# A change to a kernel

A Trainium2 kernel in Tile for eight cores. Each change is traced through the code before it is run; then its result is given, and at the end why.

## The inputs

From the reference program:

~~~python
kernel_name = 'mk_xattn_ffn_d1_seqx_r4_b8bc81'
~~~

The reference program's inputs, by name, type and shape, before any split over the cores:

~~~text
x: bfloat16 [8, 112, 1024]
ctx_4096: bfloat16 [8, 375, 1024]
L0_xattn_Wq: bfloat16 [1024, 4096]
L0_xattn_Wk: bfloat16 [1024, 512]
L0_xattn_Wv: bfloat16 [1024, 512]
L0_xattn_Wo: bfloat16 [4096, 1024]
L0_ffn_gate_w: bfloat16 [1024, 8]
L0_ffn_up_w: bfloat16 [1024, 2048]
L0_ffn_down_w: bfloat16 [2048, 1024]
L0_ffn_fc1_w: bfloat16 [1024, 512]
L0_ffn_fc2_w: bfloat16 [512, 1024]
L0_ffn_expert_w: bfloat16 [512, 512]
L0_ffn_ln_gamma: bfloat16 [1024]
L0_ffn_ln_beta: bfloat16 [1024]
~~~

## The kernel

This version passes the check below.

~~~python
import contextlib
import ml_dtypes
import numpy as np
import concourse.bass as bass
import concourse.tile as tile
from concourse import mybir
from concourse.libnrt import (
    PhysicalAddress,
    TRN2_NUM_CORES_PER_NODE,
    get_dma_mask_from_physical,
    logical_to_physical_core_id,
)
from concourse.kernels.custom_comms.operand import DstId, remote_transfer
BF = mybir.dt.bfloat16
F32 = mybir.dt.float32
ACTF = mybir.ActivationFunctionType
ALU = mybir.AluOpType
AX = mybir.AxisListType
D = 1024
NT = 112
NC_ = 375
KV = NT + NC_
KVP = 512
H2 = NT // 2
EPS = 1e-5
CN = (128, 128, 119, NT)
CS = (0, 128, 256, NC_)
def input_shard_spec():
    pair = ("core_a", "core_b")
    return {
        "x": (pair, None, None),
        "ctx_4096": (pair, None, None),
        "L0_xattn_Wq": (None, "hbm"),
        "L0_xattn_Wk": (None, "hbm"),
        "L0_xattn_Wv": (None, "hbm"),
        "L0_xattn_Wo": ("hbm", None),
    }
def _arm_info(arm):
    rank = arm.logical % 8
    first = arm.logical - rank
    phys = [
        logical_to_physical_core_id(
            (first + r) % TRN2_NUM_CORES_PER_NODE, arm.node_id_4, trn_type="TRN2"
        )
        for r in range(8)
    ]
    return rank, phys
def _engines(ps, pd, n=16):
    mask = get_dma_mask_from_physical(ps, pd)
    mine = [e for e in range(16) if mask >> e & 1][:n]
    return sum(1 << e for e in mine), len(mine)
def kernel(tc, ins, outs):
    nc = tc.nc
    x_in, ctx_in = ins["x"], ins["ctx_4096"]
    wq_in, wk_in, wv_in, wo_in = (ins["L0_xattn_" + n] for n in ("Wq", "Wk", "Wv", "Wo"))
    f = {n: ins["L0_ffn_" + n] for n in ("gate_w", "up_w", "down_w", "fc1_w", "fc2_w", "expert_w", "ln_gamma", "ln_beta")}
    out = outs[0]
    ET = mybir.EngineType
    ident_d = nc.inline_tensor(np.eye(128).astype(ml_dtypes.bfloat16), name="ident_table")
    nc.scalar.preload_act_table_set("natural_log_exp_and_others")
    with (
        tc.sbuf_pool(name="w", bufs=1) as wp,
        tc.sbuf_pool(name="work", bufs=2) as sp,
        tc.psum_pool(name="psc", bufs=2) as p_sc,
        tc.psum_pool(name="pav", bufs=2) as p_av,
        tc.psum_pool(name="psum", bufs=1) as p_sum,
        tc.psum_pool(name="pmm", bufs=3) as p_mm,
        tc.tile_pool(name="dram", bufs=1, space=bass.MemoryType.DRAM) as dp,
    ):
        def pers(name, shape, dt=BF, tag=None):
            return wp.tile(shape, dt, name=name, tag=tag or name)
        ident = pers("ident", [128, 128])
        ones = pers("ones", [128, 128])
        onesm = pers("onesm", [128, 128])
        xin = pers("xin", [NT, 2, D])
        craw = [[pers(f"craw0{c}", [128, D], tag=f"CR{c}")[0:CN[c]] for c in range(3)], []]
        wkv = pers("wkv", [128, 2, 8, 256], tag="WKV")
        wk, wv = wkv[:, 0], wkv[:, 1]
        wq = [pers("wq0", [128, 8, 1024], tag="W1"), pers("wq1", [128, 8, 1024], tag="W2")]
        wo = [pers("wo0", [128, 16, 512]), pers("wo1", [128, 16, 512])]
        up = [pers("up0", [128, 8, 1024]), pers("up1", [128, 8, 1024])]
        hTb = [pers("hT0", [128, 8, KVP], tag="HT0"), pers("hT1", [128, 8, NC_])]
        hT = [[h[:, :, CS[c]:CS[c] + CN[c]] for c in range(3)] for h in hTb]
        xT = pers("xT", [128, 8, 2, NT])
        q0 = pers("q0", [128, 2, 8, NT])
        q1 = pers("q1", [128, 2, 2, 8, H2])
        kT = [pers("kT_0", [128, 2, KV]), pers("kT_1", [128, 2, KV])]
        v = [pers("v_0", [128, 4, 256]), pers("v_1", [128, 4, 256])]
        a0 = pers("a0", [128, 16, NT])
        a1 = [pers("a1p", [128, 16, H2]), pers("a1o", [128, 16, H2])]
        part = [pers(f"part{t}", [128, 8, H2]) for t in range(2)]
        recv = [pers(f"recv{t}", [128, 8, H2]) for t in range(2)]
        own0 = pers("own0", [128, 8, H2], F32)
        rng = pers("rng", [1, 2, 8], F32)
        gamma = pers("gamma", [H2, D])
        beta = pers("beta", [H2, D])
        epst = pers("epst", [128, 1], F32)
        gate = pers("gate", [128, 8, 8])
        exw = pers("exw", [128, 4, 512])
        HALVES, WHOLE = [slice(0, 512), slice(512, D)], [slice(0, D)]
        groups = [(0, 0, H2, WHOLE), (1, 0, H2, HALVES)]
        gath = [[dp.tile([8, g[2], p.stop - p.start], BF, name=f"gath{i}{j}") for j, p in enumerate(g[3])]
                for i, g in enumerate(groups)]
        dma = nc.sync.dma_start
        wkr = wk_in.rearrange("(k p) n -> p k n", p=128)
        adma = nc.scalar.dma_start
        adma(out=craw[0][0], in_=ctx_in[0, 0:CN[0], :])
        adma(out=ident[:], in_=ident_d[:])
        adma(out=craw[0][1], in_=ctx_in[0, 128:128 + CN[1], :])
        adma(out=wk, in_=wkr)
        pid = nc.sync.partition_id()
        pid_a = nc.scalar.partition_id()
        own = (pid & 1) * H2
        oth = H2 - own
        dma(out=xin[0:H2], in_=x_in[:, bass.ds(oth, H2), :].rearrange("b s d -> s b d"))
        dma(out=xin[H2:NT], in_=x_in[:, bass.ds(own, H2), :].rearrange("b s d -> s b d"))
        dma(out=craw[0][2], in_=ctx_in[0, 256:256 + CN[2], :])
        dma(out=wv, in_=wv_in.rearrange("(k p) n -> p k n", p=128))
        wqv = wq_in.rearrange("(k p) n -> p k n", p=128)
        for i in range(4):
            dma(out=wq[0][:, :, i * 256:(i + 1) * 256], in_=wqv[:, :, i * 256:(i + 1) * 256])
        nc.gpsimd.memset(epst[:], EPS)
        nc.gpsimd.memset(ones[:], 1.0)
        nc.gpsimd.memset(onesm[:], 1.0 / D)
        mm = nc.tensor.matmul
        def rstd_of(mv, n):
            rstd = sp.tile([n, 1], F32, name="rstd", tag="rstd")
            nc.scalar.activation(rstd[:], mv[:, 1:2], ACTF.Ln, bias=epst[0:n], scale=1.0)
            nc.scalar.activation(rstd[:], rstd[:], ACTF.Exp, scale=-0.5)
            return rstd
        def aggr(st, n):
            mv = sp.tile([n, 2], F32, name="mv", tag="mv")
            nc.vector.bn_aggr(mv[:], st[:].rearrange("p a b -> p (a b)"))
            return mv
        xn, ln1 = [], {}
        def ln1_stats(b):
            st = sp.tile([NT, 2, 6], F32, name="st", tag="bnst")
            for i in range(2):
                nc.vector.bn_stats(st[:, i, :], xin[:, b, i * 512:(i + 1) * 512])
            ln1[b] = aggr(st, NT)
        def ln1_norm(b):
            mv = ln1[b]
            rstd = rstd_of(mv, NT)
            t = sp.tile([NT, D], BF, name=f"xn{b}", tag="xn", bufs=3)
            nc.vector.tensor_scalar(t[:], xin[:, b, :], mv[:, 0:1], rstd[:], op0=ALU.subtract, op1=ALU.mult)
            xn.append(t)
        evac_turn = [0]
        early = [True]
        def evac(dst, src):
            evac_turn[0] ^= 1
            if evac_turn[0] or early[0]:
                nc.scalar.copy(dst, src)
            else:
                nc.vector.tensor_copy(dst, src)
        def ctx_transpose(b, c):
            def go():
                ps = p_mm.tile([128, 8, 128], BF, name="tps", tag="mm")
                n = CN[c]
                for k in range(8):
                    nc.tensor.transpose(ps[:, k, 0:n], craw[b][c][:, k * 128:(k + 1) * 128], ident[0:n, 0:n])
                if (b, c) in ((0, 0), (0, 1)):
                    nc.vector.tensor_copy(hT[b][c], ps[:, :, 0:n])
                else:
                    evac(hT[b][c], ps[:, :, 0:n])
            return go
        def x_transpose(b):
            def go():
                ps = p_mm.tile([128, 8, 128], BF, name="tps", tag="mm")
                for k in range(8):
                    nc.tensor.transpose(ps[:, k, 0:NT], xn[b][:, k * 128:(k + 1) * 128], ident[0:NT, 0:NT])
                nc.vector.tensor_copy(xT[:, :, b, :], ps[:, :, 0:NT])
            return go
        def k_ctx(b, c):
            def go():
                ps = p_mm.tile([128, 2, 128], F32, name="kps", tag="mm")
                n = CN[c]
                for h in range(2):
                    for k in range(8):
                        mm(ps[:, h, 0:n], wk[:, k, h * 128:(h + 1) * 128], hT[b][c][:, k, :], start=(k == 0), stop=(k == 7))
                evac(kT[b][:, :, c * 128:c * 128 + n], ps[:, :, 0:n])
            return go
        def k_x(h):
            def go():
                ps = p_mm.tile([128, 2, NT], F32, name="kxps", tag="mm")
                for k in range(8):
                    mm(ps[:].rearrange("p b n -> p (b n)"), wk[:, k, h * 128:(h + 1) * 128],
                       xT[:, k].rearrange("p b n -> p (b n)"), start=(k == 0), stop=(k == 7))
                nc.vector.tensor_copy(kT[0][:, h, NC_:KV], ps[:, 0, :])
                nc.scalar.copy(kT[1][:, h, NC_:KV], ps[:, 1, :])
            return go
        def v_proj(b, c):
            def go():
                ps = p_mm.tile([128, 512], F32, name="vps", tag="mm")
                n = CN[c]
                for k in range(8):
                    lhs = hT[b][c][:, k, :] if c < 3 else xT[:, k, b, :]
                    mm(ps[0:n, 0:256], lhs, wv[:, k, :], start=(k == 0), stop=(k == 7))
                evac(v[b][0:n, c, :], ps[0:n, 0:256])
            return go
        SC = float(1.0 / np.sqrt(128.0))
        def q_proj(kv, g):
            def go():
                ps = p_mm.tile([128, 2, 2, NT], F32, name="qps", tag="mm")
                for i in range(2):
                    for k in range(8):
                        mm(ps[:, i].rearrange("p b n -> p (b n)"), wq[kv][:, k, (g + i) * 128:(g + i + 1) * 128],
                           xT[:, k].rearrange("p b n -> p (b n)"), start=(k == 0), stop=(k == 7))
                nc.vector.tensor_scalar(q0[:, kv, g:g + 2, :], ps[:, :, 0, :], SC, None, op0=ALU.mult)
                nc.scalar.mul(
                    q1[:, kv, :, g:g + 2, :].rearrange("p t g n -> p g t n"),
                    ps[:, :, 1, :].rearrange("p g (t n) -> p g t n", t=2), SC)
            return go
        def q_early(g):
            def go():
                ps = p_mm.tile([128, 2, 168], F32, name="qps", tag="mm")
                for i in range(2):
                    for k in range(8):
                        mm(ps[:, i], wq[1][:, k, (g + i) * 128:(g + i + 1) * 128],
                           xT[:, k].rearrange("p b n -> p (b n)")[:, 0:168], start=(k == 0), stop=(k == 7))
                nc.vector.tensor_scalar(q0[:, 1, g:g + 2, :], ps[:, :, 0:NT], SC, None, op0=ALU.mult)
                nc.scalar.mul(q1[:, 1, 0, g:g + 2, :], ps[:, :, NT:168], SC)
            return go
        def q_late(g):
            def go():
                ps = p_mm.tile([128, 4, H2], F32, name="qps", tag="mm")
                for i in range(4):
                    for k in range(8):
                        mm(ps[:, i], wq[1][:, k, (g + i) * 128:(g + i + 1) * 128], xT[:, k, 1, H2:NT],
                           start=(k == 0), stop=(k == 7))
                nc.scalar.mul(q1[:, 1, 1, g:g + 4, :], ps[:], SC)
            return go
        GW = 4 * NT
        agroups = []
        for kv in range(2):
            for h in (0, 4):
                agroups.append((0, kv, q0[:, kv, h:h + 4, :].rearrange("p g n -> p (g n)"),
                                a0[:, kv * 8 + h:kv * 8 + h + 4, :].rearrange("p g n -> p (g n)")))
        for t in range(2):
            for kv in range(2):
                agroups.append((1, kv, q1[:, kv, t].rearrange("p g n -> p (g n)"),
                                a1[t][:, kv * 8:(kv + 1) * 8, :].rearrange("p g n -> p (g n)")))
        att = [{} for _ in agroups]
        def stage_s(g, c):
            b, kv, q, _ = agroups[g]
            A = att[g]
            n = CN[c]
            if c == 0:
                A["pT"] = sp.tile([128, 4, GW], BF, name="pT", tag="pT")
                A["acc"] = sp.tile([128, 512], BF, name="acc", tag="acc")
            ps = p_sc.tile([128, GW], F32, name="sps", tag="sc")
            mm(ps[0:n], kT[b][:, kv, CS[c]:CS[c] + n], q, start=True, stop=True)
            nc.scalar.activation(A["pT"][0:n, c, :], ps[0:n], ACTF.Exp)
            if c:
                acc = A["acc"][0:n, 0:GW]
                nc.vector.tensor_tensor(acc, A["pT"][0:n, 0, :] if c == 1 else acc, A["pT"][0:n, c, :], op=ALU.add)
        def stage_sum(g):
            A = att[g]
            ps = p_sum.tile([128, GW], F32, name="sumps", tag="sum")
            mm(ps[:], ones[:], A["acc"][:, 0:GW], start=True, stop=True)
            A["r"] = sp.tile([128, GW], F32, name="rsum", tag="rsum")
            nc.scalar.activation(A["r"][:], ps[:], ACTF.Ln)
            nc.scalar.activation(A["r"][:], A["r"][:], ACTF.Exp, scale=-1.0)
            nc.vector.tensor_reduce(rng[:, 0, g:g + 1], ps[0:1], axis=AX.X, op=ALU.max)
            nc.vector.tensor_reduce(rng[:, 1, g:g + 1], ps[0:1], axis=AX.X, op=ALU.min)
        def stage_v(g, c):
            b, kv, _, dst = agroups[g]
            A = att[g]
            n = CN[c]
            if c == 0:
                A["av"] = p_av.tile([128, GW], F32, name="avps", tag="av")
            mm(A["av"][:], v[b][0:n, c, kv * 128:(kv + 1) * 128], A["pT"][0:n, c, :], start=(c == 0), stop=(c == 3))
            if c == 3:
                nc.vector.tensor_tensor(dst, A["av"][:], A["r"][:], op=ALU.mult)
        BIG = 1e20
        def flag_of(b):
            sl = slice(4 * b, 4 * b + 4)
            ok = sp.tile([1, 4], F32, name="ok", tag="ok")
            bad = sp.tile([1, 1], mybir.dt.int32, name="bad", tag="bad")
            nc.vector.tensor_scalar(ok[:], rng[:, 0, sl], BIG, None, op0=ALU.is_le)
            nc.vector.scalar_tensor_tensor(ok[:], rng[:, 1, sl], 1.0 / BIG, ok[:], op0=ALU.is_ge, op1=ALU.mult)
            nc.vector.tensor_reduce(ok[:, 0:1], ok[:], axis=AX.X, op=ALU.min)
            nc.vector.tensor_scalar(bad[:], ok[:, 0:1], 0.5, None, op0=ALU.is_lt)
            return bad
        def again_if(b, bad):
            rv = nc.values_load(bad[0:1, 0:1], engines=(ET.PE, ET.Activation, ET.DVE), min_val=0, max_val=1)
            with tc.If(rv > 0):
                fb = sp.tile([128, 4, GW], BF, name="fb", tag="pT")
                flat = fb[:].rearrange("p a b -> p (a b)")
                pr, pt, dg = flat[:, 0:512], flat[:, 512:1024].rearrange("p (a b) -> p a b", a=4), flat[:, 1024:1152]
                nc.vector.memset(pr[:, KV:KVP], 0.0)
                m = NT
                for _, kv, q, dst in agroups[4 * b:4 * b + 4]:
                    for j in range(4):
                        ps = p_mm.tile([128, 512], F32, name="fps", tag="mm")
                        mm(ps[0:m, 0:KV], q[:, j * m:(j + 1) * m], kT[b][:, kv, :], start=True, stop=True)
                        st = sp.tile([128, 3], F32, name="fst3", tag="fst3")
                        nc.vector.tensor_reduce(st[0:m, 0:1], ps[0:m, 0:KV], axis=AX.X, op=ALU.max, negate=True)
                        nc.scalar.activation(pr[0:m, 0:KV], ps[0:m, 0:KV], ACTF.Exp, bias=st[0:m, 0:1], scale=1.0,
                                             accum_out=st[0:m, 1:2])
                        nc.vector.reciprocal(st[0:m, 2:3], st[0:m, 1:2])
                        nc.vector.tensor_scalar(dg[0:m, 0:m], ident[0:m, 0:m], st[0:m, 2:3], None, op0=ALU.mult)
                        ps = p_mm.tile([128, 4, 128], F32, name="fpt", tag="mm")
                        for c in range(4):
                            mm(ps[:, c, 0:m], pr[0:m, CS[c]:CS[c] + 128], dg[0:m, 0:m], start=True, stop=True)
                        nc.scalar.copy(pt[:, :, 0:m], ps[:, :, 0:m])
                        ps = p_mm.tile([128, 128], F32, name="fav", tag="mm")
                        for c in range(4):
                            n = CN[c]
                            mm(ps[:, 0:m], v[b][0:n, c, kv * 128:(kv + 1) * 128], pt[0:n, c, 0:m], start=(c == 0), stop=(c == 3))
                        nc.vector.tensor_copy(dst[:, j * m:(j + 1) * m], ps[:, 0:m])
        wo_t = {}
        def wo_both(c):
            def go():
                if c % 4 == 0:
                    wo_t[0] = p_mm.tile([128, 4, NT], F32, name="wops", tag="mm")
                ps = wo_t[0]
                for h in range(16):
                    mm(ps[:, c % 4, :], wo[c // 4][:, h, (c % 4) * 128:(c % 4 + 1) * 128], a0[:, h, :],
                       start=(h == 0), stop=False, skip_group_check=True)
                mm(ps[:, c % 4, H2:NT], xin[:, 0, c * 128:(c + 1) * 128], ident[0:NT, H2:NT],
                   start=False, stop=True, skip_group_check=True)
                if c % 4 == 3:
                    nc.vector.tensor_copy(part[0][:, c - 3:c + 1, :], ps[:, :, 0:H2])
                    nc.scalar.copy(own0[:, c - 3:c + 1, :], ps[:, :, H2:NT])
            return go
        def wo_peer(c):
            def go():
                if c == 0:
                    wo_t[1] = p_mm.tile([128, 8, H2], F32, name="wop", tag="mm")
                ps = wo_t[1]
                for h in range(16):
                    mm(ps[:, c, :], wo[c // 4][:, h, (c % 4) * 128:(c % 4 + 1) * 128], a1[0][:, h, :],
                       start=(h == 0), stop=(h == 15))
                if c == 7:
                    evac(part[1][:], ps[:])
            return go
        ffn = {0: {}, 1: {}}
        down = [None, None]
        def wo_own(c):
            def go():
                if c == 0:
                    wo_t[2] = p_mm.tile([128, 8, H2], F32, name="woo", tag="mm")
                ps = wo_t[2]
                for h in range(16):
                    mm(ps[:, c, :], wo[c // 4][:, h, (c % 4) * 128:(c % 4 + 1) * 128], a1[1][:, h, :],
                       start=(h == 0), stop=False)
                mm(ps[:, c, :], xin[:, 1, c * 128:(c + 1) * 128], ident[0:NT, H2:NT], start=False, stop=True)
                if c == 7:
                    S = ffn[1]
                    S["x2"] = sp.tile([128, 8, H2], BF, name="x2", tag="x2")
                    S["sq"] = sp.tile([128, 8, H2], BF, name="sq", tag="sq")
                    nc.vector.tensor_tensor(S["x2"][:], ps[:], recv[1][:], op=ALU.add)
                    nc.vector.tensor_tensor(S["sq"][:], S["x2"][:], S["x2"][:], op=ALU.mult)
            return go
        def x2_first():
            S = ffn[0]
            S["x2"] = sp.tile([128, 8, H2], BF, name="x2", tag="x2")
            S["sq"] = sp.tile([128, 8, H2], BF, name="sq", tag="sq")
            nc.gpsimd.tensor_tensor(S["x2"][:], own0[:], recv[0][:], op=ALU.add)
            nc.gpsimd.tensor_tensor(S["sq"][:], S["x2"][:], S["x2"][:], op=ALU.mult)
        def ln2(t):
            S = ffn[t]
            def go():
                ps = p_mm.tile([128, 2, H2], F32, name="lnps", tag="mm")
                for i, s in enumerate((S["x2"], S["sq"])):
                    for k in range(8):
                        mm(ps[:, i, :], onesm[:], s[:, k, :], start=(k == 0), stop=(k == 7))
                mean = sp.tile([128, H2], F32, name="mean", tag="mean")
                var = sp.tile([128, H2], F32, name="var", tag="var")
                yc = sp.tile([128, 8, H2], F32, name="yc", tag="yc", bufs=1)
                nc.vector.tensor_copy(mean[:], ps[:, 0, :])
                nc.vector.tensor_tensor(var[:], mean[:], mean[:], op=ALU.mult)
                nc.vector.tensor_tensor(var[:], ps[:, 1, :], var[:], op=ALU.subtract)
                nc.vector.tensor_scalar(var[:], var[:], 0.0, None, op0=ALU.max)
                nc.scalar.activation(var[:], var[:], ACTF.Ln, bias=epst[:], scale=1.0)
                nc.scalar.activation(var[:], var[:], ACTF.Exp, scale=-0.5)
                nc.vector.tensor_tensor(yc[:], S["x2"][:], mean[:].unsqueeze(1).to_broadcast([128, 8, H2]), op=ALU.subtract)
                S["yT"] = sp.tile([128, 8, H2], BF, name="yT", tag="yT")
                nc.vector.tensor_tensor(S["yT"][:], yc[:], var[:].unsqueeze(1).to_broadcast([128, 8, H2]), op=ALU.mult)
            return go
        tail = [{} for _ in groups]
        def x2_rows(gi):
            t, lo, n, _ = groups[gi]
            G = tail[gi]
            def unit(i):
                def go():
                    if i == 0:
                        G["xb"] = sp.tile([n, D], BF, name="xb", tag="xn", bufs=3)
                    ps = p_sum.tile([n, 512], F32, name="x2ps", tag="sum")
                    for c in range(4):
                        mm(ps[:, c * 128:(c + 1) * 128], ffn[t]["x2"][:, i * 4 + c, lo:lo + n], ident[:], start=True, stop=True)
                    nc.vector.tensor_tensor(G["xb"][:, HALVES[i]], ps[:], beta[0:n, HALVES[i]], op=ALU.add)
                return go
            return [unit(i) for i in range(2)]
        def ffn_units(t):
            S = ffn[t]
            def gate_u():
                ps = p_mm.tile([H2, 8], F32, name="gps", tag="mm")
                for k in range(8):
                    mm(ps[:], S["yT"][:, k, :], gate[:, k, :], start=(k == 0), stop=(k == 7))
                top = sp.tile([H2, 8], F32, name="top", tag="top")
                nc.vector.max(top[:], ps[:])
                rw = sp.tile([H2, 1], F32, name="rw", tag="rw")
                nc.vector.tensor_tensor(rw[:], top[:, 0:1], top[:, 1:2], op=ALU.add)
                dg = sp.tile([H2, H2], BF, name="rwd", tag="rwd")
                nc.vector.tensor_scalar(dg[:], ident[0:H2, 0:H2], rw[:], None, op0=ALU.mult)
                S["dg"] = dg
            def fc1_u():
                ps = p_mm.tile([128, 4, H2], F32, name="f1ps", tag="mm")
                for m in range(4):
                    for k in range(8):
                        mm(ps[:, m, :], fc1[:, k, m * 128:(m + 1) * 128], S["yT"][:, k, :], start=(k == 0), stop=(k == 7))
                z = sp.tile([128, 4, H2], BF, name="z", tag="z")
                nc.scalar.copy(z[:], ps[:])
                S["z"] = z
            hid = S["hid"] = sp.tile([128, 16, H2], BF, name="hid", tag="hid")
            def up_u(j):
                def go():
                    ps = p_mm.tile([128, 4, H2], F32, name="ups", tag="mm")
                    for m in range(4):
                        for k in range(8):
                            lo = (j % 2) * 512 + m * 128
                            mm(ps[:, m, :], up[j // 2][:, k, lo:lo + 128], S["yT"][:, k, :],
                               start=(k == 0), stop=(k == 7))
                    r = sp.tile([128, 4, H2], BF, name="relu", tag="relu")
                    nc.scalar.activation(r[:], ps[:], ACTF.Relu)
                    nc.vector.tensor_tensor(hid[:, j * 4:(j + 1) * 4, :], r[:], r[:], op=ALU.mult)
                return go
            def bc_u():
                ps = p_mm.tile([128, H2], F32, name="bcps", tag="mm")
                mm(ps[:], ones[0:H2, :], S["dg"][:], start=True, stop=True)
                bc = sp.tile([128, H2], F32, name="bc", tag="bc")
                nc.vector.tensor_copy(bc[:], ps[:])
                S["bc"] = bc
            def ex_u():
                ps = p_mm.tile([128, 4, H2], F32, name="exps", tag="mm")
                for m in range(4):
                    for k in range(4):
                        mm(ps[:, m, :], exw[:, k, m * 128:(m + 1) * 128], S["z"][:, k, :], start=(k == 0), stop=(k == 3))
                e = sp.tile([128, 4, H2], BF, name="ex", tag="ex")
                nc.vector.tensor_tensor(e[:], ps[:], S["bc"][:].unsqueeze(1).to_broadcast([128, 4, H2]), op=ALU.mult)
                S["ex"] = e
            return dict(gate=gate_u, fc1=fc1_u, up=[up_u(j) for j in range(4)], bc=bc_u, ex=ex_u)
        def tail_units(gi):
            t, lo, n, _ = groups[gi]
            S, G = ffn[t], tail[gi]
            last = gi == len(groups) - 1
            pool, tag = (p_sc, "sc") if gi == 0 else (p_av, "av")
            def down_u(c):
                def go():
                    q = c // 2
                    if c % 2 == 0:
                        G["dps"] = p_mm.tile([128, 2, n], F32, name="dps", tag="mm")
                    ps = G["dps"]
                    for i in range(16):
                        mm(ps[:, c % 2, :], down[c // 4][:, i, (c % 4) * 128:(c % 4 + 1) * 128], S["hid"][:, i, lo:lo + n],
                           start=(i == 0), stop=False)
                    for i in range(4):
                        mm(ps[:, c % 2, :], fc2[:, i, c * 128:(c + 1) * 128], S["ex"][:, i, lo:lo + n], start=False, stop=(i == 3))
                    if c % 2:
                        sT = sp.tile([128, 2, n], BF, name="sT", tag="sT", bufs=4)
                        if not last or c < 7:
                            nc.scalar.copy(sT[:], ps[:])
                        else:
                            nc.vector.tensor_copy(sT[:], ps[:])
                        G["sT", q] = sT
                return go
            def back_u(q):
                def go():
                    i = q // 2
                    if q == 0:
                        G["st"] = sp.tile([n, 4, 6], F32, name="fst", tag="fst")
                    if q % 2 == 0:
                        G["fin", i] = pool.tile([n, 512], F32, name="finps", tag=tag)
                    ps = G["fin", i]
                    c0 = (q % 2) * 256
                    for c in range(2):
                        mm(ps[:, c0 + c * 128:c0 + (c + 1) * 128], G["sT", q][:, c, :], ident[:], start=True, stop=True)
                    nc.vector.bn_stats(G["st"][:, q, :], ps[:, c0:c0 + 256])
                return go
            def fin_u():
                mv = aggr(G["st"], n)
                rstd = rstd_of(mv, n)
                nmr = sp.tile([n, 1], F32, name="nmr", tag="nmr")
                u = pers(f"u{gi}", [128, D], tag=f"CR{gi}")[0:n]
                r = G["res"] = sp.tile([n, D], BF, name="res", tag="res")
                for i, h in enumerate(HALVES):
                    if last and i == 0:
                        nc.vector.scalar_tensor_tensor(u[:, h], G["fin", i][:], mv[:, 0:1], gamma[0:n, h], op0=ALU.subtract, op1=ALU.mult)
                        nc.vector.scalar_tensor_tensor(nmr[:], mv[:, 0:1], -1.0, rstd[:], op0=ALU.mult, op1=ALU.mult)
                        continue
                    if i == 0:
                        nc.vector.scalar_tensor_tensor(nmr[:], mv[:, 0:1], -1.0, rstd[:], op0=ALU.mult, op1=ALU.mult)
                    nc.scalar.activation(u[:, h], G["fin", i][:], ACTF.Identity, bias=nmr[:], scale=rstd[:])
                for i, h in enumerate(HALVES):
                    e = nc.vector if last or i else nc.gpsimd
                    if last and i == 0:
                        e.tensor_scalar(u[:, h], u[:, h], rstd[:], None, op0=ALU.mult)
                    else:
                        e.tensor_tensor(u[:, h], u[:, h], gamma[0:n, h], op=ALU.mult)
                    e.tensor_tensor(r[:, h], u[:, h], G["xb"][:, h], op=ALU.add)
            return [down_u(c) for c in range(8)], [back_u(q) for q in range(4)], fin_u
        GROUPS = [list(range(8))]
        POOL = [mybir.EngineType.Pool]
        NARMS = 4 * TRN2_NUM_CORES_PER_NODE
        coll = contextlib.ExitStack()
        cc = []
        def open_collective():
            cc.append(coll.enter_context(tc.collective(
                replica_groups=GROUPS, shared_outs=[r[:] for r in recv] + [g[:] for gt in gath for g in gt], sems=6)))
        def send_peer(t):
            tcc = cc[0]
            for arm in tc.SwitchCoreId(POOL, n=NARMS):
                rank, phys = _arm_info(arm)
                pd = phys[rank ^ 1]
                mask, n = _engines(phys[rank], pd)
                pa = PhysicalAddress.from_phys(pd)
                tcc.remote_dma_fused([remote_transfer(
                    dst_ids=[DstId(rid=arm.pa.rid, pnc=pa.pnc)], dma_engine_mask=mask,
                    remote_sem=tcc.sems[t].sem, src=part[t][:].rearrange("p a b -> p (a b)"),
                    dst=recv[t][:].rearrange("p a b -> p (a b)"))])
                tcc.wait_inc(tcc.sems[t], n, acquire=[recv[t][:]])
        def send_out(gi):
            tcc = cc[0]
            t, lo, n, pieces = groups[gi]
            res = tail[gi]["res"]
            for arm in tc.SwitchCoreId(POOL, n=NARMS):
                rank, phys = _arm_info(arm)
                for i, p in enumerate(pieces):
                    sem = tcc.sems[2 + gi + i]
                    if rank == 0:
                        total = sum(_engines(phys[r], phys[0])[1] for r in range(1, 8))
                        tcc.wait_inc(sem, total, acquire=[gath[gi][i][:]])
                    else:
                        mask, ne = _engines(phys[rank], phys[0])
                        pa = PhysicalAddress.from_phys(phys[0])
                        tcc.remote_dma_fused([remote_transfer(
                            dst_ids=[DstId(rid=arm.pa.rid, pnc=pa.pnc)], dma_engine_mask=mask,
                            remote_sem=sem.sem, src=res[:, p], dst=gath[gi][i][rank, :, :])])
            nc.sync.dma_start(out=out[t, lo:lo + n, :], in_=res[:])
            ov = out[:].rearrange("(k b) s d -> b k s d", b=2)
            for i, p in enumerate(pieces):
                gv = gath[gi][i][:].rearrange("(k h) s d -> h k s d", h=2)
                nc.sync.dma_start(out=ov[t, :, H2 + lo:H2 + lo + n, p], in_=gv[1], cond=(pid == 0))
                if gi == 0:
                    nc.sync.dma_start(out=ov[t, 1:4, lo:lo + n, p], in_=gv[0, 1:4], cond=(pid == 0))
                else:
                    nc.scalar.dma_start(out=ov[t, 1:4, lo:lo + n, p], in_=gv[0, 1:4], cond=(pid_a == 0))
        with tc.manual_schedule(engines={ET.PE, ET.Activation, ET.DVE}):
            warm = sp.tile([128, 512], BF, name="warm", tag="acc")
            nc.vector.memset(warm[:], 0.0)
            wps = p_mm.tile([128, 512], F32, name="wps", tag="mm")
            for _ in range(5):
                mm(wps[:], warm[:, 0:128], warm[:], start=True, stop=True)
            for c in range(2):
                ctx_transpose(0, c)()
            k_ctx(0, 0)()
            k_ctx(0, 1)()
            ln1_stats(0)
            ctx_transpose(0, 2)()
            ln1_norm(0)
            ln1_stats(1)
            v_proj(0, 0)()
            ln1_norm(1)
            k_ctx(0, 2)()
            v_proj(0, 1)()
            for c in range(3):
                craw[1].append(pers(f"craw1{c}", [128, D], tag=f"CR{c}")[0:CN[c]])
                dma(out=craw[1][c], in_=ctx_in[1, c * 128:c * 128 + CN[c], :])
            x_transpose(0)()
            v_proj(0, 2)()
            x_transpose(1)()
            for i in range(2):
                dma(out=wq[1][:, :, i * 512:(i + 1) * 512], in_=wqv[:, :, 1024 + i * 512:1024 + (i + 1) * 512])
            wov = wo_in.rearrange("(k p) n -> p k n", p=128)
            for i in range(2):
                dma(out=wo[i][:], in_=wov[:, :, i * 512:(i + 1) * 512])
            fc1 = pers("fc1", [128, 8, 512], tag="HT0")
            dma(out=fc1[:], in_=f["fc1_w"].rearrange("(k p) n -> p k n", p=128))
            dma(out=gate[:], in_=f["gate_w"].rearrange("(k p) n -> p k n", p=128))
            upv = f["up_w"].rearrange("(k p) n -> p k n", p=128)
            for i in range(2):
                dma(out=up[i][:], in_=upv[:, :, i * 1024:(i + 1) * 1024])
            dma(out=exw[:], in_=f["expert_w"].rearrange("(k p) n -> p k n", p=128))
            dma(out=gamma[:], in_=f["ln_gamma"][:].unsqueeze(0).to_broadcast([H2, D]))
            dma(out=beta[:], in_=f["ln_beta"][:].unsqueeze(0).to_broadcast([H2, D]))
            early[0] = False
            v_proj(0, 3)()
            for h in range(2):
                k_x(h)()
            for g in range(0, 4, 2):
                q_proj(0, g)()
        with tc.manual_schedule(engines={ET.PE}):
            f0 = ffn_units(0)
            f1 = ffn_units(1)
            def pipeline(g0, fills):
                for i in range(20):
                    g, c = g0 + i // 4, i % 4
                    fl = fills.get(i, [])
                    if i < 16:
                        stage_s(g, c)
                    for u in fl[:(len(fl) + 1) // 2]:
                        u()
                    if i >= 4:
                        if c == 1:
                            stage_sum(g - 1)
                        stage_v(g - 1, c)
                    for u in fl[(len(fl) + 1) // 2:]:
                        u()
            pipeline(0, {
                0: [q_proj(0, 4)], 2: [q_proj(0, 6)],
                4: [q_early(0)], 5: [ctx_transpose(1, 0)], 6: [q_early(2)], 7: [ctx_transpose(1, 1)],
                8: [q_early(4)], 9: [ctx_transpose(1, 2)], 10: [q_early(6)], 11: [k_ctx(1, 0)],
                13: [k_ctx(1, 1)], 15: [k_ctx(1, 2)], 17: [v_proj(1, 0)], 19: [v_proj(1, 1)]})
            downv = f["down_w"].rearrange("(k p) n -> p k n", p=128)
            def load_down(i):
                down[i] = pers(f"down{i}", [128, 16, 512], tag=f"W{i + 1}")
                dma(out=down[i][:], in_=downv[:, :, i * 512:(i + 1) * 512])
            load_down(0)
            open_collective()
            bad = flag_of(0)
            v_proj(1, 2)()
            v_proj(1, 3)()
            fc2 = pers("fc2", [128, 4, 1024], tag="WKV")
            dma(out=fc2[:], in_=f["fc2_w"].rearrange("(k p) n -> p k n", p=128))
            again_if(0, bad)
            def after_both():
                send_peer(0)
                x2_first()
            def q_done():
                load_down(1)
            pipeline(4, {
                0: [wo_both(0), wo_both(1)], 1: [wo_both(2), wo_both(3)], 2: [wo_both(4), wo_both(5)],
                3: [wo_both(6), wo_both(7), after_both], 5: [q_late(0)], 8: [q_late(4), q_done],
                17: [ln2(0)]})
            bad = flag_of(1)
            f0["fc1"]()
            f0["gate"]()
            f0["up"][0]()
            f0["bc"]()
            f0["up"][1]()
            again_if(1, bad)
            for c in range(8):
                wo_peer(c)()
            send_peer(1)
            f0["ex"]()
            f0["up"][2]()
            f0["up"][3]()
            for c in range(8):
                wo_own(c)()
            dn, bk, fin = tail_units(0)
            for c in range(2):
                dn[c]()
            ln2(1)()
            for c in range(2, 6):
                dn[c]()
            bk[0]()
            for u in x2_rows(0):
                u()
            f1["fc1"]()
            f1["gate"]()
            bk[1]()
            dn[6]()
            f1["up"][0]()
            f1["bc"]()
            f1["up"][1]()
            dn[7]()
            bk[2]()
            f1["up"][2]()
            bk[3]()
            fin()
            send_out(0)
            f1["ex"]()
            f1["up"][3]()
            for u in x2_rows(1):
                u()
            dn, bk, fin = tail_units(1)
            dn[0]()
            dn[1]()
            for q in range(1, 4):
                dn[2 * q]()
                bk[q - 1]()
                dn[2 * q + 1]()
            bk[3]()
            fin()
            send_out(1)
            coll.close()
~~~

## The check

Each version is built for the chip and then run in the instruction-level simulator with its race detector on. The run must end, and the outputs must be finite and agree with the reference within bounds. A version can fail by a data race, a semaphore race, a deadlock, NaN or inf, wrong values, a read of memory that it has not written, or a refusal by the build. The simulator fills memory that was never written with NaN and refuses most reads of bytes that still belong to an earlier tile. Tile gives a tile its slot at its first write; tiles of one tag take their slots in the order in which the code first writes them, while other ready work may be reordered; a deadlock over slots is found when the kernel is built. The race detector takes semaphore waits and drains, with what follows from them, as order. Queue order serves between TensorE's matmuls and transposes, except in the row-tile case below; on another engine it does not order a compute instruction's write after an earlier compute instruction's read, whatever the distance. It also counts as data races, when nothing orders them, two engines on one PSUM bank and 32-partition quadrant, reads included; two matmuls from different row tiles of one tiling mode into one bank and quadrant; and two Pool instructions in which different Q7 cores both read or both write the same 16 partitions, the cores being counted from each operand's start partition. A wait on an engine's compute instruction covers its earlier compute instructions. Most reads of SBUF or PSUM bytes last written under another tensor's name are refused, padding included.

## Change 1, to the kernel above

~~~diff
--- before.py
+++ after.py
@@ -283,7 +283,7 @@
             return bad
         def again_if(b, bad):
             rv = nc.values_load(bad[0:1, 0:1], engines=(ET.PE, ET.Activation, ET.DVE), min_val=0, max_val=1)
-            with tc.If(rv > 0):
+            with tc.If(rv > 0, preferred_fallthrough_block=False):
                 fb = sp.tile([128, 4, GW], BF, name="fb", tag="pT")
                 flat = fb[:].rearrange("p a b -> p (a b)")
                 pr, pt, dg = flat[:, 0:512], flat[:, 512:1024].rearrange("p (a b) -> p a b", a=4), flat[:, 1024:1152]
@@ -356,8 +356,8 @@
             S = ffn[0]
             S["x2"] = sp.tile([128, 8, H2], BF, name="x2", tag="x2")
             S["sq"] = sp.tile([128, 8, H2], BF, name="sq", tag="sq")
-            nc.gpsimd.tensor_tensor(S["x2"][:], own0[:], recv[0][:], op=ALU.add)
-            nc.gpsimd.tensor_tensor(S["sq"][:], S["x2"][:], S["x2"][:], op=ALU.mult)
+            nc.vector.tensor_tensor(S["x2"][:], own0[:], recv[0][:], op=ALU.add)
+            nc.vector.tensor_tensor(S["sq"][:], S["x2"][:], S["x2"][:], op=ALU.mult)
         def ln2(t):
             S = ffn[t]
             def go():
@@ -384,9 +384,9 @@
             G = tail[gi]
             def unit(i):
                 def go():
-                    if i == 0:
+                    if "xb" not in G:
                         G["xb"] = sp.tile([n, D], BF, name="xb", tag="xn", bufs=3)
-                    ps = p_sum.tile([n, 512], F32, name="x2ps", tag="sum")
+                    ps = (p_mm if i else p_sum).tile([n, 512], F32, name="x2ps", tag="mm" if i else "sum")
                     for c in range(4):
                         mm(ps[:, c * 128:(c + 1) * 128], ffn[t]["x2"][:, i * 4 + c, lo:lo + n], ident[:], start=True, stop=True)
                     nc.vector.tensor_tensor(G["xb"][:, HALVES[i]], ps[:], beta[0:n, HALVES[i]], op=ALU.add)
@@ -593,8 +593,8 @@
         with tc.manual_schedule(engines={ET.PE}):
             f0 = ffn_units(0)
             f1 = ffn_units(1)
-            def pipeline(g0, fills):
-                for i in range(20):
+            def pipeline(g0, fills, lo=0, hi=20):
+                for i in range(lo, hi):
                     g, c = g0 + i // 4, i % 4
                     fl = fills.get(i, [])
                     if i < 16:
@@ -619,61 +619,53 @@
             load_down(0)
             open_collective()
             bad = flag_of(0)
-            v_proj(1, 2)()
-            v_proj(1, 3)()
+            b1 = {
+                0: [v_proj(1, 2)], 1: [v_proj(1, 3)],
+                2: [wo_both(0), wo_both(1)], 3: [wo_both(2), wo_both(3)], 4: [wo_both(4), wo_both(5)],
+                5: [wo_both(6), wo_both(7), lambda: send_peer(0)], 7: [q_late(0)],
+                9: [x2_first, q_late(4), lambda: load_down(1)], 10: [ln2(0)],
+                14: [f0["fc1"]], 15: [f0["gate"]], 16: [f0["up"][0]], 17: [f0["up"][1], f0["bc"]],
+                18: [f0["ex"]], 19: [f0["up"][2]]}
+            pipeline(4, b1, 0, 2)
             fc2 = pers("fc2", [128, 4, 1024], tag="WKV")
             dma(out=fc2[:], in_=f["fc2_w"].rearrange("(k p) n -> p k n", p=128))
             again_if(0, bad)
-            def after_both():
-                send_peer(0)
-                x2_first()
-            def q_done():
-                load_down(1)
-            pipeline(4, {
-                0: [wo_both(0), wo_both(1)], 1: [wo_both(2), wo_both(3)], 2: [wo_both(4), wo_both(5)],
-                3: [wo_both(6), wo_both(7), after_both], 5: [q_late(0)], 8: [q_late(4), q_done],
-                17: [ln2(0)]})
+            pipeline(4, b1, 2, 20)
             bad = flag_of(1)
-            f0["fc1"]()
-            f0["gate"]()
-            f0["up"][0]()
-            f0["bc"]()
-            f0["up"][1]()
+            f0["up"][3]()
+            dn, bk, fin = tail_units(0)
+            for c in range(4):
+                dn[c]()
             again_if(1, bad)
+        with tc.manual_schedule(engines={ET.PE, ET.Activation, ET.DVE}):
             for c in range(8):
                 wo_peer(c)()
             send_peer(1)
-            f0["ex"]()
-            f0["up"][2]()
-            f0["up"][3]()
             for c in range(8):
                 wo_own(c)()
-            dn, bk, fin = tail_units(0)
-            for c in range(2):
-                dn[c]()
+            bk[0]()
+            dn[4]()
+            bk[1]()
+            dn[5]()
             ln2(1)()
-            for c in range(2, 6):
-                dn[c]()
-            bk[0]()
-            for u in x2_rows(0):
-                u()
+            dn[6]()
+            x2_rows(0)[0]()
+            dn[7]()
+            bk[2]()
+            x2_rows(0)[1]()
             f1["fc1"]()
             f1["gate"]()
-            bk[1]()
-            dn[6]()
+            bk[3]()
             f1["up"][0]()
             f1["bc"]()
+            f1["ex"]()
             f1["up"][1]()
-            dn[7]()
-            bk[2]()
             f1["up"][2]()
-            bk[3]()
+            x2_rows(1)[0]()
+            f1["up"][3]()
+            x2_rows(1)[1]()
             fin()
             send_out(0)
-            f1["ex"]()
-            f1["up"][3]()
-            for u in x2_rows(1):
-                u()
             dn, bk, fin = tail_units(1)
             dn[0]()
             dn[1]()
~~~

### Trace

**1. The diff, hunk by hunk.**
- `again_if`: `tc.If` gains `preferred_fallthrough_block=False`. The body is unchanged.
- `x2_first`: two ops move from Pool to DVE. Buffers: `own0`, `recv[0]`, `x2`, `sq`.
- `x2_rows`: `xb` is made on first need; unit 1 takes its PSUM from tag `mm` instead of `sum`.
- `pipeline`: gains `lo`, `hi`.
- Main order: batch 1's pipeline is split around `again_if(0)`; the FFN of part 0 moves into its fills, and `dn[0..3]` before `again_if(1)`.
- The remainder runs under a manual schedule for PE, Activation and DVE, with a new interleaving.

**2. The If keyword.** It plausibly selects which block falls through. The definition of `tc.If` is left out, so its acceptance rests on an unseen line. The predicate and body do not change. Nothing printed makes it a fault.

**3. `x2_first` on DVE.** `own0` is F32 SBUF, `recv[0]` BF SBUF, output BF SBUF, all `[128, 8, 56]` from partition 0. The Trainium skill's VectorE page warns about two SBUF inputs starting in different quadrants; both start in quadrant 0 here.

Is the remote write ordered before the DVE read? `tcc.wait_inc(tcc.sems[t], n, acquire=[recv[t][:]])` makes Pool's wait the producer of `recv[0]`, and the DVE read depends on that. `wo_own` uses the same shape for `recv[1]`: a DVE read after a Pool wait. `sq` reads `x2` on the same engine; Tile supplies the semaphore.

Can the blocked DVE stop the send? The send needs `part[0]`, written in `wo_both(3)` and `wo_both(7)`. The chain `part` → send → `wait_inc` → `x2` is a dependency chain on each core, and the peer's send needs nothing from this core's `x2`. No cycle.

**4. Split pipeline, trips 0 and 1 (groups 4, c=0 and 1).** `stage_s(4, 0)` takes a `pT` slot and `stage_s(4, 1)` first writes `acc`. The fills run `v_proj(1, 2)` and `v_proj(1, 3)`, each a single-item list and so in the first half. `i >= 4` is false, so no `stage_v` runs. `fc2` then takes `WKV`, whose last reader is `v_proj(1, 3)`: in order.

Does `fb` (tag `pT`, two slots) collide with group 4's live `pT`? Sequence: g2 slot 0, g3 slot 1, g4 slot 0, `fb` slot 1. Group 3's last read is `stage_v(3, 3)` at trip 19 of the first pipeline, so slot 1 is free. Group 5 first writes at trip 4, after the If, into slot 1 again. Group 4 keeps slot 0 until trip 7. No slot is awaited from a later instruction.

Across this If no `mm` tile is half built: both `v_proj` tiles are evacuated and `wo_both(0)` starts at trip 2. The fallback may rewrite `a0`; its readers in `wo_both` all follow. Closed.

**5. Trips 2 to 9.** Trip 2: `wo_both(0)`, then `wo_both(1)`; trip 3: chunks 2 and 3, finishing the first `wops` tile. Trips 4 and 5 hold the second tile while `stage_v(4, 0)`, `stage_sum(4)` and `stage_v(4, 1)` use `av` and `sum`. Trip 5 has three fills: chunks 6 and 7 before the V stage, `send_peer(0)` after it. `part[0]` is complete by then.

Trip 7 runs `q_late(0)`. Trip 9 splits two and one: `x2_first`, `q_late(4)`, then `load_down(1)`. `down1` takes `W2` from `wq1`, whose last reader is `q_late(4)`: in order. Group 7 needs `q1[:, 1, 1]` at trip 12, after both `q_late` calls.

`v[1]` chunks 2 and 3 are first read at trips 6 and 7, well after trips 0 and 1.

**6. Trips 10 to 19.** `ln2(0)` at 10 looks up `S["x2"]` and `S["sq"]` when run, set at trip 9. `yT` then feeds `fc1` (14), `gate` (15), `up[0]` (16).

Does `ex` find `bc`? Trip 17 runs `up[1]` first and `bc` after the V stage; `bc` reads `dg` from trip 15. Trip 18's `ex` reads `z` (14) and `bc` (17). `up[2]` at 19 and `up[3]` afterwards complete all 16 chunks of `hid`. Every name is bound before use.

**7. `dn[0..3]` before `again_if(1)`.** They read `down[0]`, all of `hid`, `fc2` and `ex`, all written. Two `dps` tiles are closed at c=1 and c=3, with ACT copies into `sT` q=0 and 1. No accumulation stays open over the If. `bad = flag_of(1)` follows `stage_sum(7)` at trip 17, so `rng` columns 4 to 7 exist. The fallback rewrites `a1`; `wo_peer` and `wo_own` come after it.

**8. The last block under strict order: is any slot released only by a later instruction of a blocked engine?**
- `mm` (3): `wop`, `woo`, `dps45`, `lnps`, `dps67`, `x2ps`, `f1ps`. `lnps` needs `wop`'s evac; `dps67` needs the DVE add on `woo`; `x2ps` needs `dps45`'s copy at `dn[5]`; `f1ps` needs `lnps`. Each release is earlier in program order.
- `sc` (2): `fin` 0 at `bk[0]`, `fin` 1 at `bk[2]`, both held to `fin()`. Nothing else takes `sc`; group 1 uses `av`.
- `sum` (1): `x2_rows(0)[0]`, then `x2_rows(1)[0]`, the first evacuated long before.
- `sT` (4): group 0 fills four; group 1's first needs the slot read by `bk[0]`.
- `xn` (3): `xn0`, `xn1`, `xb0`, `xb1`; the fourth takes `xn0`'s slot, dead since `x_transpose(0)`.
- `yc` (1): its first tile was consumed in `ln2(0)`.

All producers precede consumers: `bk[2]` after `dn[5]`, `bk[3]` after `dn[7]`, `f1["ex"]` after `bc`, and group 1's downs after `f1["up"][3]`. With forward dependencies on all three fixed queues there is no local cycle.

**9. `x2_rows` called twice per group.** `x2_rows(0)[1]` builds new units, but `G = tail[gi]` is shared, so `"xb" not in G` is false and both halves go to one `xb`. Unit 1's `[56, 512]` F32 is one bank of 2 KiB. The Trainium skill's PSUM page allows one bank per matmul output; each matmul writes 128 columns. Overlapping `start=True` clears bits only, and each matmul here is a complete group, so earlier columns keep their values. `fin` reads `G["xb"]` after both halves.

**10. Sends and waits.** The semaphore indices stay 0, 1, 2, 3, 4, and each wait's count comes from unchanged code. `send_peer(1)` precedes the DVE add waiting on `recv[1]`, and its `part[1]` evac precedes that add on either engine. Pool has group 0's half of `fin`, then `send_out(0)`, then `send_out(1)`; no DVE, ACT or PE work of group 1 needs Pool after the `recv[1]` wait. The ACT-issued DMAs come at the end of ACT's order, behind only Pool waits that other cores satisfy.

**11. Context nesting.** The collective opens in the PE block and now closes in the next block, so the scopes overlap rather than nest. The code of both managers is left out; no printed line makes this a fault.

**12. Weighing.** No ordering, slot, name or shape fault follows from the printed lines. The riskiest new access is DVE's read of `recv[0]`, closed by `acquire=[recv[t][:]]` on Pool's wait. Next is `fb` taking `pT` with group 4 live, closed by `stage_v(3, 3)` having freed the other slot. Some doubt remains over the new keyword and the overlapping scopes. The forecast is a pass.

Verdict before the run: it passes the check (chance of passing: 80 in 100).

### Result

The version passed the check.

## Why change 1 passed

A near version deadlocked:

~~~text
concourse.bass_interp.DeadlockException: Deadlock detected!
Tile fps_2813 (needed by I-2810, BassTileConditionalBlock from kernel.py::286) is waiting for a slot of tag 'mm' of pool 'pmm' (bufs=3); only 1 of that tag's slots is held (by dps_2777), but this control-flow block can't start until as many are free as its body uses.
If the tiles on a line above must be live at the same time, raise bufs= for their tag or give some of them another tag.
Core 0, ins I-3121, InstMatmult from kernel.py::332 deadlocked waiting for instruction I-2831, InstTensorCopy from kernel.py::310 to complete in instruction I-3121
[cut]
~~~

From that version to this one:

~~~diff
--- before.py
+++ after.py
@@ -635,5 +635,5 @@
             f0["up"][3]()
             dn, bk, fin = tail_units(0)
-            for c in range(3):
+            for c in range(4):
                 dn[c]()
             again_if(1, bad)
@@ -644,10 +644,9 @@
             for c in range(8):
                 wo_own(c)()
-            dn[3]()
             bk[0]()
             dn[4]()
+            bk[1]()
+            dn[5]()
             ln2(1)()
-            dn[5]()
-            bk[1]()
             dn[6]()
             x2_rows(0)[0]()
~~~

The easiest place to break is `again_if(1, bad)`. Its body makes `mm` tiles `fps`, `fpt` and `fav`, and the near version's message states the rule: a control-flow block cannot start until as many slots of the tag are free as its body uses. `pmm` has `bufs=3`, and the message says one held slot is already too many.

`down_u` allocates `dps` only when `c % 2 == 0` and copies it to `sT` only under `if c % 2:`. The near version stopped at `for c in range(3):`, so `dn[2]` opened a second `dps` before the If and `dn[3]()`, which ends its use, came after `wo_own`. The `dps` tile needed `dn[3]`, which `manual_schedule` keeps behind `wo_peer` on PE; `wo_peer` waits for the `a1` that the If's body writes, and the If needed the tile's slot. The message names it: `only 1 of that tag's slots is held (by dps_2777)`.

Here `for c in range(4):` runs chunks 0 to 3, so both `dps` tiles are copied out before the If. At `again_if(0, bad)` the same holds: the only `mm` tiles of trips 0 and 1 are those of `v_proj`, which are evacuated, and `wo_both(0)` starts at trip 2. The moves of `bk[1]`, `dn[5]` and `ln2(1)` were not run separately; nothing in the message points to them.

On a chip. No chip run of this version is shown, and a pass in the simulator leaves that open.

The trace in hindsight. Step 7 decided it: "Two `dps` tiles are closed at c=1 and c=3". Step 4 made the matching check at the first If, "no `mm` tile is half built", though neither step gave the builder's free-slot rule.

Step 3 is false in "Pool's wait the producer of `recv[0]`" and in "a DVE read after a Pool wait": `wait_inc` by default executes nothing on Pool; the DVE read itself waits, through `acquire=[recv[t][:]]`. Step 10 is false in "behind only Pool waits": those DMAs wait as readers of `gath`. Step 12 repeats the error in "on Pool's wait" and ranked that read above the slots at the If.

Steps 2 and 11 rested on left-out lines; the pass settles both doubts for the checker.

To carry over. When work is moved ahead of a Tile `If` under a manual schedule, count the tiles of each tag the body uses that are still open at the If, and check that each one's last use precedes it, or that as many of the tag's slots are free beside them as the body uses.
